# A change to a kernel

A Trainium2 kernel in raw Bass. Each change is traced through the code before it is run; then its result is given, and at the end why.

## The inputs

From the reference program:

~~~python
kernel_name = 'mk_macaron_d1_jaxref_r8_591c04'
~~~

The reference program's inputs, by name, type and shape:

~~~text
L0_attn_x: float32 [4, 512, 128]
L0_attn_Wa: float32 [128, 16]
L0_attn_ba: float32 [16]
L0_attn_We: float32 [128, 16]
L0_attn_be: float32 [16]
L0_attn_Wi: float32 [128, 128]
L0_attn_Wo: float32 [128, 128]
L0_attn_Wv: float32 [128, 128]
L0_attn_Wout: float32 [128, 128]
L0_attn_chi: float32 [16]
L0_attn_beta_p: float32 [16]
L0_attn_iv_p: float32 [16]
L0_attn_ov_p: float32 [16]
L0_ffn_gate_w: float32 [128, 8]
L0_ffn_Wg: float32 [8, 128, 256]
L0_ffn_Wu: float32 [8, 128, 256]
L0_ffn_Wd: float32 [8, 256, 128]
~~~

## The kernel

This version passes the check below. Parts that the changes do not touch are left out, as marked.

~~~python
import math
from contextlib import ExitStack
import concourse.bass as bass
from concourse import mybir
P = 128
F32 = mybir.dt.float32
F32R = mybir.dt.float32r
F16 = mybir.dt.float16
BF16 = mybir.dt.bfloat16
U32 = mybir.dt.uint32
I32 = mybir.dt.int32
ALU = mybir.AluOpType
ACT = mybir.ActivationFunctionType
AX = mybir.AxisListType
LOWEST = -3.0e38
LN_EPS = 1e-5
SUM_EPS = 1e-8
class Steps:
    def __init__(self, eng, sem, turn=0, per=0):
        self.eng, self.sem, self.before, self.n, self.per = eng, sem, turn * per, 0, per
    def did(self, ins):
        self.n += 1
        ins.then_inc(self.sem, 1)
    def settle(self):
        self.eng.wait_ge(self.sem, self.before + self.n)
    def end_turn(self):
        assert self.n == self.per, (self.n, self.per)
def macaron_block(nc, x_in, Wa, ba, We, be, Wi, Wo, Wv, Wout, chi, beta_p, iv_p, ov_p, gate_w, Wg, Wu, Wd, out):
    B, S, D = x_in.shape
    H = Wa.shape[1]
    DH = D // H
    E, _, I = Wg.shape
    K = max(1, int(S / E * 2))
    C = S // P
    CL = C // 2
    T = B * C
    BE = B * E
    MI = I // P
    G = 4
    HG = H // G
    PAIRS = HG // 2
    VW = 32
    SCORE_SCALE = 1.0 / math.sqrt(DH)
    assert D == P and K == P and S == 512 and DH == 8 and H == 16 and MI == 2 and E == 8 and BE == 32
    with ExitStack() as ctx:
        def sb(name, shape, dt=F32):
            return ctx.enter_context(nc.sbuf_tensor(name, shape, dt))
        def sem(name):
            return ctx.enter_context(nc.semaphore(name))
# ... lines 50 to 53 left out
        earlier = sb("earlier", [P, P], F16)
# ... lines 55 to 91 left out
        slot = sb("slot", [P, C, BE], F16)
# ... lines 93 to 108 left out
        q_stack = sb("q_stack", [P, G, PAIRS, S], F32R)
        k_stack = sb("k_stack", [P, G, HG, S], F32R)
        v_ext = sb("v_ext", [P, G, C, HG, VW])
        neg_max = sb("neg_max", [P, G, C, HG])
        max_rows = sb("max_rows", [HG, 2, S], F32R)
# ... lines 114 to 125 left out
        wy_lo = part_hi[:].rearrange("p u q (b d) -> p u (q b) d", d=D)[:, :, B:2 * B]
        place = q_stack[:].rearrange("p (u b) q s -> p u (b q) s", u=2)
        moeT = combined[:].rearrange("p (b c) d -> p b (c d)", b=B)
        w_rot = sb("w_rot", [P, D])
        hp = sb("hp", [P, 16])
        row_i = sb("row_i", [P, 2], I32)
        parts_dram = nc.dram_tensor("parts_dram", [2, B, H, DH, 4, S], F32, kind="Internal").ap()
        zero_rows_dram = nc.dram_tensor("zero_rows_dram", [PAIRS, S], F32, kind="Internal").ap()
        ps = ctx.enter_context(nc.psum_tensor("ps", [P, 8, 512], F32))
# ... lines 135 to 143 left out
        def by(n, name):
            return [sem(f"{name}{i}") for i in range(n)]
        dve_norm, var_ready, std_ready = by(3, "dve_norm"), by(3, "var_ready"), by(3, "std_ready")
        xn_ready, xn_turned, xnT_ready = by(3, "xn_ready"), by(3, "xn_turned"), by(3, "xnT_ready")
        pool_halves, halves_ready = by(2, "pool_halves"), by(2, "halves_ready")
        logits_ready, dve_route, shifted_ready = by(2, "logits_ready"), by(2, "dve_route"), by(2, "shifted_ready")
# ... lines 150 to 167 left out
        qk_projected, qk_hi_ready, qk_lo_ready = sem("qk_projected"), sem("qk_hi_ready"), sem("qk_lo_ready")
        hi_stored, lo_stored = ([by(2, f"{name}_stored{u}_") for u in range(2)] for name in ("hi", "lo"))
        vae_projected, vae_ready = sem("vae_projected"), sem("vae_ready")
        gate_exp_ready, gate_one_ready, gates_ready = sem("gate_exp_ready"), sem("gate_one_ready"), sem("gates_ready")
        swap_ready, wout_swapped, dve_rot, act_rot, rot_ready = (
            sem("swap_ready"), sem("wout_swapped"), sem("dve_rot"), sem("act_rot"), sem("rot_ready"))
        stacks_loaded, max_rows_loaded = by(G, "stacks_loaded"), by(G, "max_rows_loaded")
        max_scores_ready = sem("max_scores_ready")
        max_taken = sem("max_taken")
        max_turned, max_rows_ready = sem("max_turned"), sem("max_rows_ready")
        scores_ready = sem("scores_ready")
        probs_ready = sem("probs_ready")
        probs_used = sem("probs_used")
        values_ready = sem("values_ready")
        heads_copied = sem("heads_copied")
        heads_turned = sem("heads_turned")
        dve_heads = sem("dve_heads")
        heads_normed = sem("heads_normed")
        combined_turned, combinedT_ready = sem("combined_turned"), sem("combinedT_ready")
        attention_out, x_attended = sem("attention_out"), sem("x_attended")
        head_starts = [(hidden_ready[l], MI) for l in range(2)] + [(weighted_ready[l], 1) for l in range(2)] + [
            (scatter_done[l], 2) for l in range(2)] + [
            (max_taken, 2), (scores_ready, 1), (probs_ready, 2), (probs_used, 2), (heads_copied, 1),
            (heads_turned, 2), (heads_normed, 1)]
        MAX_UNITS = HG * C
        EXP_UNITS = HG * 2
        TURN_BANK, OUT_BANK = (0, 0, 0, 4), (1, 1, 1, 5)
        NORM_AT = 13
        def after(i, o, per, more=0):
            return i * (2 * per) + (per * o + more)
        block = ctx.enter_context(nc.Block())
        @block.sync
        def _(sp):
            for b in range(B):
                sp.dma_start(x[:, b * C:(b + 1) * C, :], x_in[b].rearrange("(c p) d -> p c d", p=P)).then_inc(x_loaded[b], 16)
            sp.dma_start(gate_sb[:], gate_w).then_inc(gate_loaded, 16)
            def load_expert(l, e, u):
                sp.dma_start(wg_sb[:, u:u + 1, :], Wg.rearrange("e d i -> d e i")[:, bass.ds(e, 1), :]).then_inc(expert_loaded[l][u], 16)
                sp.dma_start(wu_sb[:, u:u + 1, :], Wu.rearrange("e d i -> d e i")[:, bass.ds(e, 1), :]).then_inc(expert_loaded[l][u], 16)
                sp.dma_start(wd_sb[:, u:u + 1], Wd.rearrange("e (m p) d -> p e m d", p=P)[:, bass.ds(e, 1)]).then_inc(expert_loaded[l][u], 16)
            load_expert(0, 0, 0)
            load_expert(0, 1, 1)
            for dst, src in ((wi_sb[:], Wi), (wo_sb[:], Wo), (wvae_sb[:, 0:D], Wv), (wvae_sb[:, D:D + H], Wa),
                             (wvae_sb[:, D + H:], We), (wout_sb[:], Wout),
                             (bias_row[:, D:D + H], ba.rearrange("(a h) -> a h", a=1).broadcast_to([P, H])),
# ... lines 213 to 217 left out
            def load_experts(l):
                with sp.Fori(1, E // 2) as i:
                    for u in range(2):
                        sp.wait_ge(down_done[l], 2 * i + (u - 1))
                        load_expert(l, 2 * i + u, u)
            load_experts(0)
            sp.wait_ge(consts_made, 7)
            sp.dma_start(zero_rows_dram, zeros[0:PAIRS].bitcast(F32).rearrange("p (a t) -> p a t", a=1).broadcast_to([PAIRS, 2, S // 2])).then_inc(zero_rows_stored, 16)
            def store_parts(b):
                for qk in range(2):
                    blocks = parts_dram[qk, b].rearrange("h d (m n) t -> m n (h d) t", m=2)
                    for half, (parts, ready, stored) in enumerate(((part_hi, qk_hi_ready, hi_stored), (part_lo, qk_lo_ready, lo_stored))):
                        sp.wait_ge(ready, 2 * b + qk + 1)
                        twice = blocks[half] if qk == 0 else blocks[:, half]
                        sp.dma_start(twice.rearrange("n r t -> r n t"),
                                     parts[:, b % 2, qk, :].bitcast(F32).unsqueeze(1).broadcast_to([P, 2, S])).then_inc(stored[b % 2][qk], 16)
            def load_stacks(b, g):
                for qk in range(2):
                    rows = parts_dram[qk].rearrange("b (g pp jj) d a t -> g jj b (d a) pp t", g=G, pp=PAIRS)
                    for jj in range(2):
                        at = slice(64 * jj, 64 * jj + 4 * DH)
                        stack = q_stack[at, g] if qk == 0 else k_stack[at, g].rearrange("r (pp jj) t -> r jj pp t", jj=2)[:, jj]
                        sp.dma_start(stack.bitcast(F32), rows[g, jj, bass.ds(b, 1)].squeeze(0)).then_inc(stacks_loaded[g], 16)
            def clear_max_rows(g):
                for jj in range(2):
                    sp.dma_start(q_stack[64 * jj + 4 * DH:64 * jj + 4 * DH + 1, g].bitcast(F32), zero_rows_dram).then_inc(stacks_loaded[g], 16)
            def load_max_rows(n, g):
                sp.wait_ge(max_rows_ready, n + 1)
                for jj in range(2):
                    sp.dma_start(q_stack[64 * jj + 32:64 * jj + 33, g].bitcast(F32),
                                 max_rows[2 * jj:2 * jj + 2, g % 2, :].bitcast(F32)).then_inc(max_rows_loaded[g], 16)
            sp.wait_ge(scattered[0], B)
            sp.wait_ge(zero_rows_stored, 16)
            sp.wait_ge(attention_consts, 3)
            for g in range(G):
                clear_max_rows(g)
            store_parts(0)
            store_parts(1)
            for g in range(G):
                for qk in range(2):
                    sp.wait_ge(hi_stored[0][qk], 16)
                    sp.wait_ge(lo_stored[0][qk], 16)
                load_stacks(0, g)
                if g < 2:
                    store_parts(2 + g)
            load_max_rows(0, 0)
            for u in range(2):
                for qk in range(2):
                    sp.wait_ge(hi_stored[u][qk], 16 * B // 2)
                    sp.wait_ge(lo_stored[u][qk], 16 * B // 2)
            load_max_rows(1, 1)
            with sp.Fori(0, B - 1) as b:
                for step in range(1, G + 1):
                    n = b * G + step
                    sp.wait_ge(scores_ready, n * EXP_UNITS + 1)
                    clear_max_rows((step + 3) % G)
                    load_stacks(b + 1, (step + 3) % G)
                    load_max_rows(n + 1, (step + 1) % G)
            for step in range(1, G - 1):
                load_max_rows((B - 1) * G + step + 1, step + 1)
            sp.wait_ge(down_done[0], E)
            load_expert(1, 0, 0)
            load_expert(1, 1, 1)
            load_experts(1)
            for b in range(B):
                sp.wait_ge(x_added[1], b + 1)
                sp.dma_start(out[b].rearrange("(c p) d -> p c d", p=P), x[:, b * C:(b + 1) * C, :]).then_inc(out_stored, 16)
            sp.wait_ge(out_stored, 16 * B)
        @block.gpsimd
        def _(pool):
# ... lines 288 to 307 left out
            def attention_constants():
                nc.gpsimd.memset(bias_row[:, 0:D], 0.0).then_inc(pool_consts, 1)
                nc.gpsimd.memset(v_ext[:], 0.0).then_inc(pool_consts, 1)
                nc.gpsimd.memset(k_stack[:].bitcast(F32), 0.0).then_inc(pool_consts, 1)
                pool.wait_ge(pool_consts, 5)
                nc.gpsimd.memset(v_ext[:, :, :, :, DH + 1:DH + 2], 1.0).then_inc(attention_consts, 1)
                for jj in range(2):
                    pool.wait_ge(attention_consts, 1 + jj)
                    ones_rows = k_stack[64 * jj + 4 * DH:64 * jj + 4 * DH + 1].rearrange("r g (pp jj) t -> r g jj pp t", jj=2)[:, :, jj]
                    nc.gpsimd.memset(ones_rows.bitcast(F32), 1.0).then_inc(attention_consts, 1)
            def halves(l):
                for b in range(B):
                    t = slice(b * C, (b + 1) * C)
                    pool.wait_ge(xn_ready[2 * l], C * (b + 1))
                    nc.gpsimd.tensor_copy(xn_hi[:, t], xn[:, t]).then_inc(pool_halves[l], 1)
                    pool.wait_ge(pool_halves[l], b + 1)
                    nc.gpsimd.tensor_tensor(xn_lo[:, t], xn[:, t], xn_hi[:, t], ALU.subtract).then_inc(halves_ready[l], 1)
# ... lines 325 to 347 left out
            def extend_values(b):
                for g in range(G):
                    if not isinstance(b, int):
                        pool.wait_ge(probs_used, b * (2 * G) + (2 * (g - G) + 4))
                    heads = slice(g * HG, (g + 1) * HG)
                    ex = expression[:, bass.ds(b * C, C), heads].unsqueeze(3)
                    v = vae[:, bass.ds(b * C, C), g * HG * DH:(g + 1) * HG * DH].rearrange("p c (j d) -> p c j d", d=DH)
                    nc.gpsimd.tensor_tensor(v_ext[:, g, :, :, 0:DH], v, ex.broadcast_to([P, C, HG, DH]), ALU.mult).then_inc(values_ready, 1)
                    nc.gpsimd.tensor_copy(v_ext[:, g, :, :, DH:DH + 1], ex).then_inc(values_ready, 1)
            extend_values(0)
# ... lines 358 to 362 left out
        def _(act):
            def root(n, b):
                t = slice(b * C, (b + 1) * C)
                act.wait_ge(var_ready[n], b + 1)
                nc.scalar.activation(std[:, t], mean_var[:, t, 1], ACT.Sqrt).then_inc(std_ready[n], 1)
            def copy_xnT(n, b):
                act.wait_ge(xn_turned[n], b + 1)
                nc.scalar.copy(xnT[:, b, :], ps[:, b, :]).then_inc(xnT_ready[n], 1)
            def rotation():
                act.wait_ge(attn_weights_loaded, 16 * 12)
                nc.scalar.activation(hp[:, 0:3], head_params[:, 0:3], ACT.Exp, scale=-1.0).then_inc(act_rot, 1)
                nc.scalar.activation(hp[:, 3:4], head_params[:, 3:4], ACT.Tanh).then_inc(act_rot, 1)
                act.wait_ge(rot_ready, 1)
                nc.scalar.activation(hp[:, 10:12], hp[:, 8:10], ACT.Sin).then_inc(act_rot, 1)
            def route(l):
                act.wait_ge(shifted_ready[l], 1)
                nc.scalar.activation(expo[:], shifted[:], ACT.Exp).then_inc(exp_ready[l], 1)
                if l == 0:
                    rotation()
                for n in range(2 * B):
                    b, first = n // 2, 4 * (n % 2)
                    act.wait_ge(gathered[l], b + 1)
                    nc.scalar.copy(picked[:, first:first + 4, b, :],
                                   ps[:, 4 + n % 4, :].rearrange("p (e s) -> p e s", e=4)).then_inc(picked_ready[l], 1)
            def experts(l):
                def silus(i, o):
                    for m in range(MI):
                        act.wait_ge(gate_up_done[l], after(i, o, 2 * MI, 2 * m + 1))
                        act.wait_ge(hidden_ready[l], after(i, o, MI, m + 1))
                        nc.scalar.activation(silu[:, m, :], ps[:, 4 + 2 * m, :], ACT.Silu).then_inc(silu_ready[l], 1)
                def copy_down(i, o):
                    act.wait_ge(down_done[l], after(i, o, 1, 1))
                    nc.scalar.copy(down_out[:], ps[:, 6, :]).then_inc(down_copied[l], 1)
                silus(0, 0)
                with act.Fori(0, E // 2 - 1) as i:
                    for o in (1, 2):
                        copy_down(i, o - 1)
                        silus(i, o)
                copy_down(0, E - 2)
                silus(0, E - 1)
                copy_down(0, E - 1)
                for b in range(B):
                    act.wait_ge(scattered[l], b + 1)
                    nc.scalar.mul(moeT[:, b, :], ps[:, b, :], 0.5).then_inc(moeT_ready[l], 1)
            root(0, 0)
            for b in range(B):
                if b < B - 1:
                    root(0, b + 1)
                copy_xnT(0, b)
            route(0)
            experts(0)
            def copy_qk_hi(b):
                for qk in range(2):
                    act.wait_ge(qk_projected, 2 * b + qk + 1)
                    if b >= 2:
                        act.wait_ge(hi_stored[b % 2][qk], 16 * (b // 2))
                    nc.scalar.copy(part_hi[:, b % 2, qk, :], ps[:, 4 + qk, :]).then_inc(qk_hi_ready, 1)
            root(1, 0)
            root(1, 1)
            copy_xnT(1, 0)
            root(1, 2)
            copy_qk_hi(0)
            copy_xnT(1, 1)
            root(1, 3)
            copy_xnT(1, 2)
            copy_qk_hi(1)
            copy_xnT(1, 3)
            copy_qk_hi(2)
            copy_qk_hi(3)
            act.wait_ge(vae_ready, T // 2)
            nc.scalar.activation(gate_exp, vae[:, :, D:], ACT.Exp, scale=-1.0).then_inc(gate_exp_ready, 1)
            def copy_max_rows(n, slot):
                act.wait_ge(max_turned, n + 1)
                nc.scalar.copy(max_rows[:, slot, :], ps[0:HG, 7, :]).then_inc(max_rows_ready, 1)
            copy_max_rows(0, 0)
            def copy_heads(n, slot):
                act.wait_ge(probs_used, n * 2 + 4)
                act.wait_ge(heads_turned, n + 1)
                nc.scalar.copy(heads_out[:, slot, :], ps[:, 6, :]).then_inc(heads_copied, 1)
            def attend(n, g, has_before, has_next):
                for k in range(EXP_UNITS):
                    banks = slice(2 + 2 * (k % 2), 4 + 2 * (k % 2))
                    act.wait_ge(scores_ready, n * EXP_UNITS + (k + 2))
                    act.wait_ge(probs_used, n * 2 + (k // 4 + 1))
                    nc.scalar.activation(probs[:, k].rearrange("p c s -> p (c s)"), ps[:, banks, :].rearrange("p c s -> p (c s)"),
                                         ACT.Exp, scale=SCORE_SCALE).then_inc(probs_ready, 1)
                    if k == 1 and has_next:
                        copy_max_rows(n + 1, (g + 1) % 2)
                    if k == 3 and has_before:
                        copy_heads(n - 1, (g - 1) % 2)
            attend(0, 0, False, True)
            with act.Fori(0, B - 1) as b:
                for step in range(1, G + 1):
                    attend(b * G + step, step % G, True, True)
# ... lines 457 to 469 left out
        def _(dve):
            def norm_stats(n, b, steps):
                tiles = range(b * C, (b + 1) * C)
                for t in tiles:
                    steps.did(nc.vector.bn_stats(out=stats[:, t, :], in_=x[:, t, :]))
                steps.settle()
                for t in tiles:
                    steps.did(nc.vector.bn_aggr(out=mean_var[:, t, :], in_=stats[:, t, :]))
                steps.settle()
                v = mean_var[:, b * C:(b + 1) * C, 1]
                nc.vector.tensor_scalar(v, v, LN_EPS, None, ALU.add).then_inc(var_ready[n], 1)
            def norm_apply(n, b, steps):
                t0 = slice(b * C, (b + 1) * C)
                dve.wait_ge(std_ready[n], b + 1)
                steps.did(nc.vector.reciprocal(rstd[:, t0], std[:, t0]))
                steps.settle()
                for t in range(b * C, (b + 1) * C):
                    nc.vector.tensor_scalar(xn[:, t, :], x[:, t, :], mean_var[:, t, 0:1], rstd[:, t:t + 1],
                                            ALU.subtract, ALU.mult).then_inc(xn_ready[n], 1)
            def rotation_angles(steps):
# ... lines 490 to 493 left out
                for s in range(2):
                    nc.vector.tensor_copy(swapped[:, :, s], straight[:, :, 1 - s]).then_inc(swap_ready, 1)
                steps.did(nc.vector.tensor_scalar(row_i[:, 1:2], row_i[:, 0:1], 4, None, ALU.bitwise_and))
                dve.wait_ge(act_rot, 2)
                steps.did(nc.vector.tensor_scalar(hp[:, 0:3], hp[:, 0:3], 1.0, None, ALU.add))
                steps.settle()
                steps.did(nc.vector.tensor_scalar(hp[:, 15:16], row_i[:, 1:2], -0.5, 1.0, ALU.mult, ALU.add))
# ... lines 501 to 506 left out
                steps.settle()
                nc.vector.tensor_scalar(hp[:, 9:10], hp[:, 7:8], math.pi / 2, None, ALU.add).then_inc(rot_ready, 1)
            def rotation_rows(steps):
                steps.did(nc.vector.tensor_tensor(hp[:, 12:13], hp[:, 5:6], hp[:, 6:7], ALU.mult))
# ... lines 511 to 523 left out
            def route(l):
# ... lines 525 to 577 left out
                steps.settle()
                nc.vector.scalar_tensor_tensor(out=slot[:], in0=slot_before[:], scalar=1.0, in1=taken[:],
                                               op0=ALU.add, op1=ALU.mult).then_inc(slot_ready[l], 1)
                dve.wait_ge(slot_ready[l], 1)
                for b in range(B):
                    for c in range(C):
                        nc.vector.tensor_tensor(pick[:, b, c], slot_row[:].unsqueeze(1).broadcast_to([P, E, K]),
                                                slot[:, c, b * E:(b + 1) * E].unsqueeze(2).broadcast_to([P, E, K]),
                                                ALU.is_equal).then_inc(pick_ready[l], 1)
                dve.wait_ge(facts_gathered[l], 1)
                facts_by_slot = ps[:, 1, 0:5 * BE].rearrange("p (r w) -> p r w", w=5)
                nc.vector.tensor_reduce(indexT[:].rearrange("p b e -> p (b e)"), facts_by_slot[:, :, 0:2], AX.X, ALU.add).then_inc(slot_facts_ready[l], 1)
                nc.vector.tensor_reduce(gateT[:].rearrange("p b e -> p (b e)"), facts_by_slot[:, :, 2:5], AX.X, ALU.add).then_inc(slot_facts_ready[l], 1)
            def experts(l):
                def make_place(i, o):
                    u = o % 2
                    dve.wait_ge(scatter_done[l], after(i, o, 1, 1))
                    for b in range(B):
                        nc.vector.tensor_scalar(place[:, u, b, :], token_row[:], indexT[:, b, bass.ds(2 * i + o, 1)], None,
                                                ALU.is_equal).then_inc(place_ready[l], 1)
                def gate_times_up(i, o):
                    u = o % 2
                    for m in range(MI):
                        dve.wait_ge(silu_ready[l], after(i, o, MI, m + 1))
                        dve.wait_ge(gate_up_done[l], after(i, o, 2 * MI, 2 * m + 2))
                        nc.vector.tensor_tensor(hidden[:, u, m, :], silu[:, m, :], ps[:, 5 - m, :], ALU.mult).then_inc(hidden_ready[l], 1)
                def weigh(i, o, before=True):
                    u = o % 2
                    dve.wait_ge(down_turned[l], after(i, o, 1, 1))
                    if before:
                        dve.wait_ge(scatter_ready[l], after(i, o, 2))
                    nc.vector.tensor_tensor(weighted[:], ps[:, 7, :].rearrange("p (b d) -> p b d", b=B),
                                            gateT[:, :, bass.ds(2 * i + o, 1)].broadcast_to([P, B, D]), ALU.mult).then_inc(weighted_ready[l], 1)
                    dve.wait_ge(weighted_ready[l], after(i, o, 1, 2))
                    dve.wait_ge(scatter_done[l], after(i, o, 1, 1))
                    nc.vector.tensor_copy(wy_hi[:, u], weighted[:]).then_inc(scatter_ready[l], 1)
                    dve.wait_ge(scatter_ready[l], after(i, o, 2, 1))
                    nc.vector.tensor_tensor(wy_lo[:, u], weighted[:], wy_hi[:, u].bitcast(F32), ALU.subtract).then_inc(scatter_ready[l], 1)
                gate_times_up(0, 0)
                dve.wait_ge(slot_facts_ready[l], 2)
                make_place(0, 0)
                gate_times_up(0, 1)
                weigh(0, 0, before=False)
                make_place(0, 1)
                with dve.Fori(0, E // 2 - 1) as i:
                    for o in (2, 3):
                        gate_times_up(i, o)
                        weigh(i, o - 1)
                        make_place(i, o)
                weigh(0, E - 1)
            def add_moe(l, b):
                dve.wait_ge(moe_turned[l], b + 1)
                xs = x[:, b * C:(b + 1) * C, :].rearrange("p c d -> p (c d)")
                nc.vector.tensor_tensor(xs, xs, ps[:, 4 + b, :], ALU.add).then_inc(x_added[l], 1)
            def take_max(n, g, u):
                col, qt = u // C, u % C
                dve.wait_ge(max_scores_ready, n * MAX_UNITS + (u + 1))
                nc.vector.tensor_reduce(neg_max[:, g, qt, col:col + 1], ps[:, u % 2, :], AX.X, ALU.max, negate=True).then_inc(max_taken, 1)
            def take_maxima(n):
                for u in range(MAX_UNITS):
                    take_max(n, n, u)
            steps = Steps(dve, dve_norm[0])
            for b in range(B):
                dve.wait_ge(x_loaded[b], 16)
                norm_stats(0, b, steps)
                if b > 0:
                    norm_apply(0, b - 1, steps)
            norm_apply(0, B - 1, steps)
            route(0)
            experts(0)
            def split_qk_lo(b):
                for qk in range(2):
                    dve.wait_ge(qk_hi_ready, 2 * b + qk + 1)
                    if b >= 2:
                        dve.wait_ge(lo_stored[b % 2][qk], 16 * (b // 2))
                    nc.vector.tensor_tensor(part_lo[:, b % 2, qk, :], ps[:, 4 + qk, :], part_hi[:, b % 2, qk, :].bitcast(F32),
                                            ALU.subtract).then_inc(qk_lo_ready, 1)
            def add_bias(b):
                for w in range(2):
                    n = 2 * b + w
                    dve.wait_ge(vae_projected, n + 1)
                    nc.vector.tensor_tensor(vae[:, 2 * n:2 * n + 2, :], ps[:, 6 + w, 0:2 * (D + 2 * H)].rearrange("p (t f) -> p t f", t=2),
                                            bias_row[:].unsqueeze(1).broadcast_to([P, 2, D + 2 * H]), ALU.add).then_inc(vae_ready, 1)
            steps = Steps(dve, dve_norm[1])
            for b in range(B):
                add_moe(0, b)
                dve.wait_ge(x_added[0], b + 1)
                norm_stats(1, b, steps)
                if b > 0:
                    norm_apply(1, b - 1, steps)
            split_qk_lo(0)
            norm_apply(1, B - 1, steps)
            dve.wait_ge(attention_consts, 3)
            add_bias(0)
            for b in range(1, B):
                split_qk_lo(b)
                add_bias(b)
            take_maxima(0)
            dve.wait_ge(gate_exp_ready, 1)
            nc.vector.tensor_scalar(gate_one, gate_exp, 1.0, None, ALU.add).then_inc(gate_one_ready, 1)
            dve.wait_ge(gate_one_ready, 1)
            nc.vector.reciprocal(expression[:], gate_one[:, :, H:]).then_inc(gates_ready, 1)
            nc.vector.tensor_scalar(z_weight[:], gate_one[:, :, 0:H], SUM_EPS, None, ALU.mult).then_inc(gates_ready, 1)
            dve.wait_ge(gates_ready, 2)
            def norm_heads(b, g, steps, between=lambda: None):
                n = b * G + g
                dve.wait_ge(heads_turned, n + 3)
                o = ps[:, 7, :].rearrange("p (c j w) -> p c j w", c=C, j=HG)
                zw = z_weight[:, bass.ds(b * C, C), g * HG:(g + 1) * HG]
                steps.did(nc.vector.tensor_tensor(den_a[:], o[:, :, :, DH + 1], zw, ALU.mult))
                between()
                steps.settle()
                steps.did(nc.vector.tensor_tensor(den_b[:], o[:, :, :, DH], den_a[:], ALU.add))
                between()
                steps.settle()
                steps.did(nc.vector.reciprocal(den_r[:], den_b[:]))
                between()
                steps.settle()
                dst = combined[:, bass.ds(b * C, C), g * HG * DH:(g + 1) * HG * DH].rearrange("p c (j d) -> p c j d", j=HG)
                nc.vector.tensor_tensor(dst, o[:, :, :, 0:DH], den_r[:].unsqueeze(3).broadcast_to([P, C, HG, DH]),
                                        ALU.mult).then_inc(heads_normed, 1)
            def attend(b, step, steps, has_max):
                n = b * G + step
                units = iter(range(MAX_UNITS) if has_max else ())
                def take(count):
                    for _ in range(count):
                        u = next(units, None)
                        if u is not None:
                            take_max(n + 2, (step + 2) % G, u)
                take(NORM_AT)
                if step > 0:
                    norm_heads(b, step - 1, steps, lambda: take(1))
                take(MAX_UNITS)
            take_maxima(1)
            attend(0, 0, None, True)
            with dve.Fori(0, B - 1) as b:
                steps = Steps(dve, dve_heads, b, 3 * G)
# ... lines 715 to 717 left out
            def copy_combined(b):
                dve.wait_ge(combined_turned, b + 1)
                nc.vector.tensor_copy(combinedT[:, b, :], ps[:, TURN_BANK[b], :]).then_inc(combinedT_ready, 1)
            def add_attention(b):
                dve.wait_ge(attention_out, b + 1)
                xs = x[:, b * C:(b + 1) * C, :].rearrange("p c d -> p (c d)")
                nc.vector.tensor_tensor(xs, xs, ps[:, OUT_BANK[b], :], ALU.add).then_inc(x_attended, 1)
                dve.wait_ge(x_attended, b + 1)
                norm_stats(2, b, norm_steps)
# ... lines 727 to 749 left out
        def _(pe):
            def chunk(c):
                return slice(c * P, (c + 1) * P)
            def turn_xn(n, b):
                for c in range(C):
                    pe.wait_ge(xn_ready[n], C * b + c + 1)
                    last = nc.tensor.transpose(ps[:, b, chunk(c)], xn[:, C * b + c, :], ident[:])
                last.then_inc(xn_turned[n], 1)
            def logits(l, b):
                pe.wait_ge(xnT_ready[2 * l], b + 1)
                for c in range(C):
                    col = ((c % CL * 2 + c // CL) * B + b) * E
                    last = nc.tensor.matmul(ps[:, 4, col:col + E], xnT[:, b, chunk(c)], gate_sb[:], start=True, stop=True)
                last.then_inc(logits_ready[l], 1)
            def route(l):
# ... lines 765 to 768 left out
                if l == 0:
                    pe.wait_ge(swap_ready, 2)
                    pe.wait_ge(attn_weights_loaded, 16 * 12)
                    nc.tensor.matmul(ps[:, 7, 0:D], swap_rows[:], wout_sb[:], start=True, stop=True).then_inc(wout_swapped, 1)
                pe.wait_ge(threshold_ready[l], 1)
                nc.tensor.transpose(ps[:, 6, 0:BE], threshold_row[:], ident[0:BE, 0:BE]).then_inc(threshold_turned[l], 1)
                pe.wait_ge(consts_made, 7)
                pe.wait_ge(marks_ready[l], 4)
# ... lines 777 to 803 left out
            def experts(l):
                pe.wait_ge(picked_ready[l], 2 * B)
                def gate_up(i, o):
                    u = o % 2
                    pe.wait_ge(expert_loaded[l][u], 48 * i + 48 * (o // 2) + 48)
                    rhs = picked[:, bass.ds(2 * i + o, 1)].rearrange("p e b s -> p (e b s)")
                    for m in range(MI):
                        cols = slice(m * P, (m + 1) * P)
                        if m == 1 and o > 0:
                            pe.wait_ge(down_copied[l], after(i, o, 1))
                        nc.tensor.matmul(ps[:, 4 + 2 * m, :], wg_sb[:, u, cols], rhs, start=True, stop=True).then_inc(gate_up_done[l], 1)
                        if m == 1:
                            pe.wait_ge(silu_ready[l], after(i, o, MI, 1))
                        nc.tensor.matmul(ps[:, 5 - m, :], wu_sb[:, u, cols], rhs, start=True, stop=True).then_inc(gate_up_done[l], 1)
                def down(i, o):
                    u = o % 2
                    pe.wait_ge(hidden_ready[l], after(i, o, MI, 2 * MI))
                    for m in range(MI):
                        last = nc.tensor.matmul(ps[:, 6, :], wd_sb[:, u, m, :], hidden[:, u, m, :], start=(m == 0), stop=(m == MI - 1))
                    last.then_inc(down_done[l], 1)
                def turn_down(i, o):
                    pe.wait_ge(down_copied[l], after(i, o, 1, 1))
                    pe.wait_ge(weighted_ready[l], after(i, o, 1, 1))
                    for b in range(B):
                        last = nc.tensor.transpose(ps[:, 7, chunk(b)], down_out[:, chunk(b)], ident[:])
                    last.then_inc(down_turned[l], 1)
                def scatter(i, o, final):
                    u = o % 2
                    pe.wait_ge(place_ready[l], after(i, o, B, B))
                    pe.wait_ge(scatter_ready[l], after(i, o, 2, 2))
                    for b in range(B):
                        nc.tensor.matmul(ps[:, b, :], wy_hi[:, u, b, :], place[:, u, b, :], start=False, stop=False, skip_group_check=True)
                        last = nc.tensor.matmul(ps[:, b, :], wy_lo[:, u, b, :], place[:, u, b, :], start=False, stop=final, skip_group_check=True)
                        if final:
                            last.then_inc(scattered[l], 1)
                    if not final:
                        last.then_inc(scatter_done[l], 1)
                gate_up(0, 0)
                pe.wait_ge(slot_facts_ready[l], 2)
                for b in range(B):
                    nc.tensor.matmul(ps[:, b, :], zeros[:, 0:P], zeros[:], start=True, stop=True)
                down(0, 0)
                gate_up(0, 1)
# ... lines 847 to 858 left out
                for b in range(B):
                    pe.wait_ge(moeT_ready[l], b + 1)
                    for c in range(C):
                        last = nc.tensor.transpose(ps[:, 4 + b, chunk(c)], moeT[:, b, chunk(c)], ident[:])
                    last.then_inc(moe_turned[l], 1)
            pe.wait_ge(ident_made, 1)
            turn_xn(0, 0)
            pe.wait_ge(gate_loaded, 16)
            for b in range(1, B):
                turn_xn(0, b)
                logits(0, b - 1)
            logits(0, B - 1)
            route(0)
            experts(0)
            def project_qk(b):
                pe.wait_ge(xnT_ready[1], b + 1)
                if b == 0:
                    pe.wait_ge(x_added[0], 2)
                for qk, w in enumerate((wi_sb, wo_sb)):
                    if b > 0:
                        pe.wait_ge(qk_lo_ready, 2 * (b - 1) + qk + 1)
                    nc.tensor.matmul(ps[:, 4 + qk, :], w[:], xnT[:, b, :], start=True, stop=True).then_inc(qk_projected, 1)
            def project_vae(b):
                if b == 0:
                    pe.wait_ge(x_added[0], B)
                for w in range(2):
                    if b > 0:
                        pe.wait_ge(vae_ready, 2 * (b - 1) + w + 1)
                    for c in range(2):
                        f = slice(c * (D + 2 * H), (c + 1) * (D + 2 * H))
                        last = nc.tensor.matmul(ps[:, 6 + w, f], xnT[:, b, chunk(2 * w + c)], wvae_sb[:], start=True, stop=True)
                    last.then_inc(vae_projected, 1)
            turn_xn(1, 0)
            project_qk(0)
            turn_xn(1, 1)
            turn_xn(1, 2)
            project_vae(0)
            project_qk(1)
            project_vae(1)
            turn_xn(1, 3)
            for b in (2, 3):
                project_qk(b)
                project_vae(b)
            def max_scores(n, g, u):
                col, qt = u // C, u % C
                jj, pp = col // 2, col % 2
                pe.wait_ge(max_taken, n * MAX_UNITS + (u + 1))
                nc.tensor.matmul(ps[:, u % 2, :], q_stack[:, g, pp, chunk(qt)], k_stack[:, g, 2 * pp + jj, :],
                                 start=True, stop=True).then_inc(max_scores_ready, 1)
            def turn_max(n, g, normed):
                pe.wait_ge(max_taken, n * MAX_UNITS + (MAX_UNITS + 2))
                if normed is not None:
                    pe.wait_ge(heads_normed, normed)
                for qt in range(C):
                    last = nc.tensor.transpose(ps[0:HG, 7, chunk(qt)], neg_max[:, g, qt, :], ident[:])
                last.then_inc(max_turned, 1)
            def scores(n, g, k):
                cp, j = k // 4, k % 4
                pe.wait_ge(probs_ready, n * EXP_UNITS + (k + 1))
                for cc in range(2):
                    last = nc.tensor.matmul(ps[:, 2 + 2 * (k % 2) + cc, :], k_stack[:, g, j, chunk(2 * cp + cc)], q_stack[:, g, j // 2, :],
                                            start=True, stop=True)
                last.then_inc(scores_ready, 1)
                return last
            def products(n, g, cp, cc):
                pe.wait_ge(probs_ready, n * EXP_UNITS + (4 * cp + 4 + 2))
                if cp == 0 and cc == 0:
                    pe.wait_ge(values_ready, 2 * n + 2)
                    pe.wait_ge(heads_copied, n + 1)
                for j in range(HG):
                    last = nc.tensor.matmul(ps[32 * j:32 * j + 32, 6, :], v_ext[:, g, 2 * cp + cc, j, :], probs[:, 4 * cp + j, cc, :],
                                            start=(cp == 0 and cc == 0), stop=(cp == 1 and cc == 1))
                if cc == 1:
                    last.then_inc(probs_used, 1)
            def turn_heads(n, g, rows):
                pe.wait_ge(heads_copied, n + 2)
                pe.wait_ge(max_rows_ready, rows)
                pe.wait_ge(heads_normed, n + 1)
                for qt in range(C):
                    last = nc.tensor.transpose(ps[:, 7, chunk(qt)], heads_out[:, g % 2, chunk(qt)], ident[:])
                last.then_inc(heads_turned, 1)
            def attend(b, step, first=False, last_batch=False):
                g, n = step % G, b * G + step
                pe.wait_ge(max_rows_loaded[g], (b + step // G) * 32 + 32)
                has_max = not last_batch or step < 2
                if has_max:
                    pe.wait_ge(stacks_loaded[(g + 2) % G], (b + (step + 2) // G) * 96 + 96)
                has_next = not last_batch or step < G - 1
                for k in range(EXP_UNITS):
                    scores(n, g, k)
                    if has_max:
                        max_scores(n + 2, (g + 2) % G, 2 * k)
                    if k == 0 and has_next:
                        turn_max(n + 1, (g + 1) % G, None if first else n)
                    if last_batch and step > 1:
                        done = 2 * (step - 2) + k // 4
                        if k % 4 == 0 and done < B - 1:
                            turn_combined(done)
                        if k % 4 == 2 and done < B - 1:
                            project_out(done)
                    if not first and k in (1, 3):
                        products(n - 1, (g - 1) % G, 1, k // 2)
                    if k in (5, 7):
                        products(n, g, 0, k // 2 - 2)
                    if not first and k == 6:
                        turn_heads(n - 1, g - 1, n + (2 if has_next else 1))
                    if has_max:
                        max_scores(n + 2, (g + 2) % G, 2 * k + 1)
            for n in range(2):
                pe.wait_ge(stacks_loaded[n], 96)
                for u in range(MAX_UNITS):
                    max_scores(n, n, u)
                if n == 0:
                    pe.wait_ge(vae_ready, 2 * B)
                    turn_max(0, 0, None)
            pe.wait_ge(qk_lo_ready, 2 * B)
            attend(0, 0, first=True)
            with pe.Fori(0, B - 1) as b:
                for step in range(1, G + 1):
                    attend(b, step)
            def turn_combined(b):
                pe.wait_ge(heads_normed, G * (b + 1) + 1)
                if 0 < b < B - 1:
                    pe.wait_ge(combinedT_ready, b)
                for c in range(C):
                    last = nc.tensor.transpose(ps[:, TURN_BANK[b], chunk(c)], combined[:, C * b + c, :], ident[:])
                last.then_inc(combined_turned, 1)
            def project_out(b):
                pe.wait_ge(combinedT_ready, b + 1)
                if 0 < b < B - 1:
                    pe.wait_ge(x_attended, b)
                for c in range(C):
                    last = nc.tensor.matmul(ps[:, OUT_BANK[b], chunk(c)], combinedT[:, b, chunk(c)], w_rot[:], start=True, stop=True)
                last.then_inc(attention_out, 1)
            for step in range(1, G):
# ... lines 994 to 1010 left out
_INS = ["L0_attn_x", "L0_attn_Wa", "L0_attn_ba", "L0_attn_We", "L0_attn_be", "L0_attn_Wi", "L0_attn_Wo", "L0_attn_Wv",
        "L0_attn_Wout", "L0_attn_chi", "L0_attn_beta_p", "L0_attn_iv_p", "L0_attn_ov_p", "L0_ffn_gate_w", "L0_ffn_Wg",
        "L0_ffn_Wu", "L0_ffn_Wd"]
_OUTS = [((4, 512, 128), "float32")]
def kernel(**inputs):
# ... lines 1016 to 1021 left out
    for name in _INS:
        a = _np.ascontiguousarray(inputs[name])
        arrays[f"in_{name}_dram"] = a
        args.append(nc.dram_tensor(f"in_{name}_dram", a.shape, _mybir.dt.from_np(a.dtype), kind="ExternalInput").ap())
    for i, (shape, dtype) in enumerate(_OUTS):
        dt = _mybir.dt.from_np(_np.dtype(dtype))
        args.append(nc.dram_tensor(f"out_{i}_dram", shape, dt, kind="ExternalOutput").ap())
# ... lines 1029 to 1033 left out
~~~

## The check

Each version is built for the chip and then run in the instruction-level simulator with its race detector on. The run must end, and the outputs must be finite and agree with the reference within bounds. A version can fail by a data race, a semaphore race, a deadlock, NaN or inf, wrong values, a read of memory that it has not written, or a refusal by the build. The simulator fills memory that was never written with NaN and refuses most reads of bytes that still belong to an earlier tile.

## Change 1, to the kernel above

~~~diff
--- before.py
+++ after.py
@@ -191,6 +191,7 @@
             (heads_turned, 2), (heads_normed, 1)]
         MAX_UNITS = HG * C
         EXP_UNITS = HG * 2
+        FIRST_BANKS = 4
         TURN_BANK, OUT_BANK = (0, 0, 0, 4), (1, 1, 1, 5)
         NORM_AT = 13
         def after(i, o, per, more=0):
@@ -252,20 +253,21 @@
             for g in range(G):
                 clear_max_rows(g)
             store_parts(0)
+            for qk in range(2):
+                sp.wait_ge(hi_stored[0][qk], 16)
+                sp.wait_ge(lo_stored[0][qk], 16)
+            load_stacks(0, 0)
             store_parts(1)
-            for g in range(G):
-                for qk in range(2):
-                    sp.wait_ge(hi_stored[0][qk], 16)
-                    sp.wait_ge(lo_stored[0][qk], 16)
+            for g in range(1, G):
                 load_stacks(0, g)
-                if g < 2:
-                    store_parts(2 + g)
             load_max_rows(0, 0)
+            store_parts(2)
+            store_parts(3)
+            load_max_rows(1, 1)
             for u in range(2):
                 for qk in range(2):
                     sp.wait_ge(hi_stored[u][qk], 16 * B // 2)
                     sp.wait_ge(lo_stored[u][qk], 16 * B // 2)
-            load_max_rows(1, 1)
             with sp.Fori(0, B - 1) as b:
                 for step in range(1, G + 1):
                     n = b * G + step
@@ -417,6 +419,9 @@
                     if b >= 2:
                         act.wait_ge(hi_stored[b % 2][qk], 16 * (b // 2))
                     nc.scalar.copy(part_hi[:, b % 2, qk, :], ps[:, 4 + qk, :]).then_inc(qk_hi_ready, 1)
+            def copy_max_rows(n, slot):
+                act.wait_ge(max_turned, n + 1)
+                nc.scalar.copy(max_rows[:, slot, :], ps[0:HG, 7, :]).then_inc(max_rows_ready, 1)
             root(1, 0)
             root(1, 1)
             copy_xnT(1, 0)
@@ -428,13 +433,10 @@
             copy_qk_hi(1)
             copy_xnT(1, 3)
             copy_qk_hi(2)
+            copy_max_rows(0, 0)
             copy_qk_hi(3)
             act.wait_ge(vae_ready, T // 2)
             nc.scalar.activation(gate_exp, vae[:, :, D:], ACT.Exp, scale=-1.0).then_inc(gate_exp_ready, 1)
-            def copy_max_rows(n, slot):
-                act.wait_ge(max_turned, n + 1)
-                nc.scalar.copy(max_rows[:, slot, :], ps[0:HG, 7, :]).then_inc(max_rows_ready, 1)
-            copy_max_rows(0, 0)
             def copy_heads(n, slot):
                 act.wait_ge(probs_used, n * 2 + 4)
                 act.wait_ge(heads_turned, n + 1)
@@ -629,13 +631,13 @@
                 dve.wait_ge(moe_turned[l], b + 1)
                 xs = x[:, b * C:(b + 1) * C, :].rearrange("p c d -> p (c d)")
                 nc.vector.tensor_tensor(xs, xs, ps[:, 4 + b, :], ALU.add).then_inc(x_added[l], 1)
-            def take_max(n, g, u):
+            def take_max(n, g, u, banks=2):
                 col, qt = u // C, u % C
                 dve.wait_ge(max_scores_ready, n * MAX_UNITS + (u + 1))
-                nc.vector.tensor_reduce(neg_max[:, g, qt, col:col + 1], ps[:, u % 2, :], AX.X, ALU.max, negate=True).then_inc(max_taken, 1)
+                nc.vector.tensor_reduce(neg_max[:, g, qt, col:col + 1], ps[:, u % banks, :], AX.X, ALU.max, negate=True).then_inc(max_taken, 1)
             def take_maxima(n):
                 for u in range(MAX_UNITS):
-                    take_max(n, n, u)
+                    take_max(n, n, u, FIRST_BANKS)
             steps = Steps(dve, dve_norm[0])
             for b in range(B):
                 dve.wait_ge(x_loaded[b], 16)
@@ -669,10 +671,12 @@
             norm_apply(1, B - 1, steps)
             dve.wait_ge(attention_consts, 3)
             add_bias(0)
-            for b in range(1, B):
+            split_qk_lo(1)
+            add_bias(1)
+            take_maxima(0)
+            for b in (2, 3):
+                add_bias(b)
                 split_qk_lo(b)
-                add_bias(b)
-            take_maxima(0)
             dve.wait_ge(gate_exp_ready, 1)
             nc.vector.tensor_scalar(gate_one, gate_exp, 1.0, None, ALU.add).then_inc(gate_one_ready, 1)
             dve.wait_ge(gate_one_ready, 1)
@@ -879,11 +883,14 @@
                         pe.wait_ge(qk_lo_ready, 2 * (b - 1) + qk + 1)
                     nc.tensor.matmul(ps[:, 4 + qk, :], w[:], xnT[:, b, :], start=True, stop=True).then_inc(qk_projected, 1)
             def project_vae(b):
+                pe.wait_ge(xnT_ready[1], b + 1)
                 if b == 0:
                     pe.wait_ge(x_added[0], B)
                 for w in range(2):
                     if b > 0:
                         pe.wait_ge(vae_ready, 2 * (b - 1) + w + 1)
+                    if b == 3 and w == 1:
+                        pe.wait_ge(max_rows_ready, 1)
                     for c in range(2):
                         f = slice(c * (D + 2 * H), (c + 1) * (D + 2 * H))
                         last = nc.tensor.matmul(ps[:, 6 + w, f], xnT[:, b, chunk(2 * w + c)], wvae_sb[:], start=True, stop=True)
@@ -896,14 +903,14 @@
             project_qk(1)
             project_vae(1)
             turn_xn(1, 3)
-            for b in (2, 3):
-                project_qk(b)
-                project_vae(b)
-            def max_scores(n, g, u):
+            project_qk(2)
+            project_vae(2)
+            def max_scores(n, g, u, banks=2):
                 col, qt = u // C, u % C
                 jj, pp = col // 2, col % 2
-                pe.wait_ge(max_taken, n * MAX_UNITS + (u + 1))
-                nc.tensor.matmul(ps[:, u % 2, :], q_stack[:, g, pp, chunk(qt)], k_stack[:, g, 2 * pp + jj, :],
+                if banks == 2 or n * MAX_UNITS + u >= 2:
+                    pe.wait_ge(max_taken, n * MAX_UNITS + (u + 3 - banks))
+                nc.tensor.matmul(ps[:, u % banks, :], q_stack[:, g, pp, chunk(qt)], k_stack[:, g, 2 * pp + jj, :],
                                  start=True, stop=True).then_inc(max_scores_ready, 1)
             def turn_max(n, g, normed):
                 pe.wait_ge(max_taken, n * MAX_UNITS + (MAX_UNITS + 2))
@@ -964,14 +971,19 @@
                         turn_heads(n - 1, g - 1, n + (2 if has_next else 1))
                     if has_max:
                         max_scores(n + 2, (g + 2) % G, 2 * k + 1)
-            for n in range(2):
+            def first_maxima(n):
                 pe.wait_ge(stacks_loaded[n], 96)
                 for u in range(MAX_UNITS):
-                    max_scores(n, n, u)
-                if n == 0:
-                    pe.wait_ge(vae_ready, 2 * B)
-                    turn_max(0, 0, None)
+                    max_scores(n, n, u, FIRST_BANKS)
+            first_maxima(0)
+            pe.wait_ge(vae_ready, 2 * 3)
+            turn_max(0, 0, None)
+            project_vae(3)
+            project_qk(3)
+            first_maxima(1)
+            pe.wait_ge(vae_ready, 2 * B)
             pe.wait_ge(qk_lo_ready, 2 * B)
+            pe.wait_ge(max_taken, 2 * MAX_UNITS + 2)
             attend(0, 0, first=True)
             with pe.Fori(0, B - 1) as b:
                 for step in range(1, G + 1):
~~~

### Trace

1. Hunks in order.
 - Constants: adds `FIRST_BANKS = 4`.
 - SP: `load_stacks(0, 0)` moves ahead of `store_parts(1)`; `store_parts(2)` and `store_parts(3)` move behind `load_max_rows(0, 0)`; `load_max_rows(1, 1)` comes before the last `hi_stored`/`lo_stored` waits.
 - ACT: `copy_max_rows(0, 0)` (bank 7, `max_rows`, `max_turned`) moves between `copy_qk_hi(2)` and `copy_qk_hi(3)`.
 - DVE: `take_max` gets `banks`; `take_maxima` reads PSUM banks 0 to 3; `take_maxima(0)` runs after `add_bias(1)`; for b = 2, 3 the bias comes before the split.
 - PE, `project_vae`: adds a wait on `xnT_ready[1]`, and for b=3, w=1 a wait on `max_rows_ready`.
 - PE, `max_scores`: `banks`, with the wait reshaped.
 - PE, order: qk(2), vae(2), `first_maxima(0)`, `turn_max(0)`, vae(3), qk(3), `first_maxima(1)`, then a wait `max_taken` 34.

2. SP counts. `stacks_loaded[0]` needs 96: `clear_max_rows` gives 2*16 and `load_stacks` 4*16, total 96. The load reads batch 0 of `parts_dram`, and the four waits for 16 on `hi_stored[0]`, `lo_stored[0]` stand before it. No later store to slot 0 has been issued at that point, so 16 means batch 0 landed.
 - For g = 1 to 3 the same data is read, already landed. The Fori still begins after all stored counts reach 32.

3. Can SP's `load_max_rows(0, 0)` hang ahead of `store_parts(2)`? It needs `max_rows_ready` 1, from ACT after `copy_qk_hi(2)`.
 - `copy_qk_hi(2)` needs `qk_projected` 5 and 6 (PE qk(2), before the maxima) and `hi_stored[0]` 16.
 - `max_turned` 1 comes from PE `turn_max(0)`, which needs `max_taken` 18 (head start 2 plus 16 takes) and `vae_ready` 6.
 - DVE gives both: `take_maxima(0)`, then `add_bias(2)`; `vae_projected` 5 and 6 come from vae(2), before the maxima on PE.
 That chain completes.

4. The rest of the startup chain.
 - PE vae(3): w=0 needs `vae_ready` 5, w=1 needs 6 and `max_rows_ready` 1; both are met.
 - PE qk(3) needs `qk_lo_ready` 5, 6 from `split_qk_lo(2)`, which DVE reaches after `add_bias(2)` with `lo_stored[0]` 16.
 - DVE loop order is bias(2), split(2), bias(3), split(3). Bias(3) needs `vae_projected` 7 and 8, which PE sends before qk(3). Split(3) needs `qk_hi_ready` 7, 8; ACT's `copy_qk_hi(3)` needs qk(3) and `hi_stored[1]` 16 from `store_parts(1)`.
 - ACT then waits `vae_ready` T//2 = 8, which exists, and DVE gets `gate_exp_ready` and reaches `take_maxima(1)`.
 - `load_max_rows(1, 1)` needs `max_rows_ready` 2, made within attend(0), which needs only `max_rows_loaded[0]` 32 and `stacks_loaded[2]` 96.
 No cycle appears.

5. Bank 7 around the moved `turn_max(0)`. `add_bias(2)` reads bank 7 last for w=1, giving `vae_ready` 6; the transpose waits for 6. ACT's copy reads bank 7, and vae(3) w=1 waits `max_rows_ready` 1 before writing it. At attend, `vae_ready` 8 covers the bias reads. Ordered both ways.

6. Reuse among the four maxima banks, by number, with the head start of 2 (take u brings `max_taken` to u+3).
 - u=0, 1: no wait. u=2: waits 1; u=3: waits 2; both are met by the head start alone.
 - u=4: waits 3, so take 0 is done and bank 0 is free. u=15: waits 14, take 11, bank 3.
 - n=1, u=0: waits 15, take 12, bank 0. Last: waits 30, take 27, bank 3.
 - attend: `max_taken` 34 means all 32 takes are done, so `scores` may write banks 2 and 3, and the two-bank scheme resumes cleanly with n=2.
 The arithmetic inside the maxima is right.

7. What held banks 0 to 3 before the first four maxima? `turn_xn(1, b)` writes `ps[:, b, chunk(c)]`, and ACT reads it in `nc.scalar.copy(xnT[:, b, :], ps[:, b, :])`, incrementing `xnT_ready[1]`. So each of the first four `max_scores` needs `xnT_ready[1]` at u+1.
 - Bank 0: project_qk(0) waits 1. Bank 1: project_qk(1) waits 2. Bank 2: project_qk(2) and project_vae(2) wait 3.
 - Bank 3: a wait for 4 appears on PE only in project_vae(3) and project_qk(3). Both now follow `first_maxima(0)`. In the earlier version project_qk(3) came before any maxima, and only banks 0 and 1 were used.

8. Does some other chain put ACT's `copy_xnT(1, 3)` before PE's u=3 matmul into bank 3?
 - ACT order: ..., `copy_qk_hi(1)`, `copy_xnT(1, 3)`, `copy_qk_hi(2)`. A signal from `copy_qk_hi(2)` or later would be needed.
 - PE's waits after `turn_xn(1, 3)`: `xnT_ready[1]` 3; `qk_lo_ready` 3, 4, which rest on `copy_qk_hi(1)`, before the copy in question; `vae_ready` 3, 4, which rest on DVE alone; `stacks_loaded[0]` 96, which rests on SP's batch 0 stores, that is `copy_qk_hi(0)`.
 - `max_taken` 2 at u=3 is the head start, printed as `(max_taken, 2)`. Even if a real take were counted, takes 0 and 1 depend on PE's own matmuls, not on ACT.
 - `qk_projected` runs from PE to ACT, the wrong direction.
 Nothing reaches the copy. The line giving the head start is left out, but expert-phase head starts sit in the same list and are consumed long before.

9. Consequence: PE writes all 512 columns of bank 3 while ACT may still be reading the transposed xn of batch 3. The Trainium skill's PSUM page says a TensorE write and a ScalarE read of one bank and quadrant at once raise PSUM_COLLISION and must be guarded by semaphore. Issue distance on PE (qk(2), vae(2)) is no order against ACT. A late copy would take scores for xnT; with usual timing the copy would finish earlier, leaving values right but the pair unordered.

10. Remaining places. DVE reading `vae` in `add_bias` writes distinct tiles. q_stack row 32 of group 0 is written by `load_max_rows(0, 0)` after `max_rows_ready` 1, which follows all takes of n=0, hence the matmuls that read the row. `expression` and `gate_exp` follow `vae_ready` 8. These close.

11. Weighing: deadlock, bank 7 and reuse counts close by the waits named above. The open pair found is `copy_xnT(1, 3)` on ACT against `max_scores(0, 0, 3)` on PE in bank 3. An ordering-based race detector is expected to report it whatever the timing. The forecast is a data race in PSUM.

Verdict before the run: it fails with a data race (chance of passing: 8 in 100).

### Result

The version failed with a data race.

~~~text
PsumBankConflict: PSUM bank conflict (core 0): PE WRITE(ps) and the earlier Activation READ(ps) both use PSUM bank 3, partitions 0-31, and nothing orders them: the earlier instruction is Activation instruction #60 and engine PE is only synchronized with Activation instructions through #59.
Prior Instruction I-701 : ACT TensorCopy wait:S[xn_turned1]>=4 out=[dt.float32@xnT_set+1536:[[2048, 128], [1, 512]]] in=[dt.float32@ps_set+1536:[[4096, 128], [1, 512]]]  update:S[xnT_ready1]++1
Current Instruction I-3178 :  PE Matmult wait:S[max_taken]>=2 out=[dt.float32@ps_set+1536:[[4096, 128], [1, 512]]] in=[dt.float32r@k_stack_set:[[8192, 128], [1, 512]], dt.float32r@q_stack_set+384:[[4096, 128], [1, 128]]] start_tensor_calc=True stop_tensor_calc=True tile_size=(128, 128) tile_position=(0, 0)  update:S[max_scores_ready]++1
~~~

## Trying a fix

Steps 7 to 9 found this fault. Activation #60 (I-701), the fourth `copy_xnT`, reads bank 3; PE I-3178, waiting only `max_taken` >= 2, writes it. PE must observe `xnT_ready[1]` at 4 before that write; one wait ahead of `first_maxima(0)` covers all four banks.

~~~diff
--- before.py
+++ after.py
@@ -976,4 +976,5 @@
                 for u in range(MAX_UNITS):
                     max_scores(n, n, u, FIRST_BANKS)
+            pe.wait_ge(xnT_ready[1], B)
             first_maxima(0)
             pe.wait_ge(vae_ready, 2 * 3)
~~~

The count of 4 arrives only after all four copies have read banks 0 to 3, so the bank 3 write is ordered. No cycle arises: `copy_xnT(1, 3)` needs `turn_xn(1, 3)` and `copy_qk_hi(1)`, whose PE work precedes the wait. No semaphore total changes. The remaining risk is a second fault in the moved SP, DVE or PE work that this message hid; the printed waits show none, which favours a pass. Chance of passing: 92 in 100.

The patched version passed the check.

The run confirms that `copy_xnT(1, 3)` and the bank 3 write are now ordered, and that the rest of the change passes in the simulator; the patched version was not run on a chip. The patch cures the fault. It gives up a possible overlap: the matmuls for u=0 to 2 now also wait for the batch 3 copy. The wait could instead stand in `first_maxima` before u=3.

## Why change 1 failed

The deciding rule comes from the Trainium skill's PSUM page: two engines that touch one bank and quadrant must be ordered by a semaphore. Before the change `project_qk(3)` supplied that order ahead of all maxima, and the maxima used banks 0 and 1 only.

On a chip the hazard is the same: that page measures such a write against such a read as an error with wrong read data. Whether the two overlap in this kernel on a chip was not run.

The trace in hindsight. The forecast was right; steps 7 and 8 decided it.

Step 8 is false in "`vae_ready` 3, 4, which rest on DVE alone": DVE reaches `add_bias(1)` after `split_qk_lo(1)`, which waits for `qk_hi_ready` 3 and 4 from ACT. Likewise "takes 0 and 1 depend on PE's own matmuls, not on ACT": `take_maxima(0)` follows that same split. Both chains end at `copy_qk_hi(1)`, before the copy, so the finding stands.

Step 4 is false in "needs only `max_rows_loaded[0]` 32 and `stacks_loaded[2]` 96": `turn_max(1, ...)` also waits for `max_taken` 34, which 32 takes plus 2 give.

Step 10 is false in "DVE reading `vae` in `add_bias`": `add_bias` reads `ps` banks 6 and 7 and `bias_row`, and writes `vae`. The finding does not rest on it.

Step 8 noted its left-out head-start line. The patched version bears the head start out, since its `turn_max(0, 0, None)` waits for 18 after only 16 takes. Its pass settles the deadlock and bank 7 doubts for the simulator.

To carry over. When a change spreads matmuls over more PSUM banks and moves an earlier phase's calls behind them, check for each newly used bank that the writer still waits, directly or through a chain of other waits, for its previous reader. A head start in a reuse semaphore does not order that reader.
